# Re-pipelining of the retention chunk loop over all engines, with the V projection staged through SBUF

A Trainium2 kernel in raw Bass, reviewed for correctness before it was run.

## The reference

~~~python
import numpy as np
import jax
import jax.numpy as jnp
def _softmax(x, axis=-1):
    return jax.nn.softmax(x, axis=axis)
def _gelu(x):
    return jax.nn.gelu(x, approximate=True)
def _silu(x):
    return jax.nn.silu(x)
def _sigmoid(x):
    return jax.nn.sigmoid(x)
def _layernorm(x, axis=-1, eps=1e-05):
    m = jnp.mean(x, axis=axis, keepdims=True)
    v = jnp.var(x, axis=axis, keepdims=True)
    return (x - m) / jnp.sqrt(v + eps)
def _scatter_add(tgt, idx, src, axis=0):
    return tgt.at[idx].add(src)
def _segment_sum(src, seg, n):
    return jax.ops.segment_sum(src, seg, n)
kernel_name = 'mk_prb_d1_jaxref_r4_e9536c'
def setup_inputs(seed: int=0):
    np.random.seed(seed)
    _w = jnp.asarray
    def _L0_attn_setup():
        import jax, jax.numpy as jnp
        import numpy as np
        D_MODEL = 256
        N_HEADS = 16
        D_HEAD = D_MODEL // N_HEADS
        B, T = (2, 512)
        EPS = 1e-05
        key = jax.random.key(seed)
        ks = jax.random.split(key, 5)
        s = 1.0 / np.sqrt(D_MODEL)
        return {'x': jax.random.normal(ks[0], (B, T, D_MODEL), dtype=jnp.float32), 'W_q': jax.random.normal(ks[1], (D_MODEL, D_MODEL), dtype=jnp.float32) * s, 'W_k': jax.random.normal(ks[2], (D_MODEL, D_MODEL), dtype=jnp.float32) * s, 'W_v': jax.random.normal(ks[3], (D_MODEL, D_MODEL), dtype=jnp.float32) * s, 'W_o': jax.random.normal(ks[4], (D_MODEL, D_MODEL), dtype=jnp.float32) * s, 'gn_weight': jnp.ones((D_MODEL,), dtype=jnp.float32), 'gn_bias': jnp.zeros((D_MODEL,), dtype=jnp.float32)}
    _L0_attn_in = _L0_attn_setup()
    def _L0_ffn_setup():
        import jax, jax.numpy as jnp
        import numpy as np
        D, H, O, E, TOPK = (256, 1024, 256, 8, 2)
        B, L = (2, 512)
        ROUTE_SCALE = 1.0
        key = jax.random.key(seed)
        ks = jax.random.split(key, 7)
        gb = float(np.sqrt(6.0 / (E + D)))
        return {'x': jax.random.normal(ks[0], (B, L, D), dtype=jnp.float32), 'gate_w': jax.random.uniform(ks[1], (E, D), jnp.float32, -gb, gb), 'gate_b': jnp.zeros((E,), jnp.float32), 'w1': jax.random.normal(ks[2], (E, D, H), jnp.float32) * 0.02, 'b1': jnp.zeros((E, H), jnp.float32), 'w2': jax.random.normal(ks[3], (E, H, O), jnp.float32) * 0.02, 'b2': jnp.zeros((E, O), jnp.float32)}
    _L0_ffn_in = _L0_ffn_setup()
    _d = {'L0_attn_x': _L0_attn_in['x'], 'L0_attn_W_q': _L0_attn_in['W_q'], 'L0_attn_W_k': _L0_attn_in['W_k'], 'L0_attn_W_v': _L0_attn_in['W_v'], 'L0_attn_W_o': _L0_attn_in['W_o'], 'L0_attn_gn_weight': _L0_attn_in['gn_weight'], 'L0_attn_gn_bias': _L0_attn_in['gn_bias'], 'L0_ffn_gate_w': _L0_ffn_in['gate_w'], 'L0_ffn_gate_b': _L0_ffn_in['gate_b'], 'L0_ffn_w1': _L0_ffn_in['w1'], 'L0_ffn_b1': _L0_ffn_in['b1'], 'L0_ffn_w2': _L0_ffn_in['w2'], 'L0_ffn_b2': _L0_ffn_in['b2']}
    _x0 = _d['L0_attn_x']
    _d['L0_attn_x'] = jax.random.normal(jax.random.fold_in(jax.random.key(seed), 1), (4, 1024, 256), dtype=_x0.dtype)
    del _x0
    return _d
def reference(L0_attn_x, L0_attn_W_q, L0_attn_W_k, L0_attn_W_v, L0_attn_W_o, L0_attn_gn_weight, L0_attn_gn_bias, L0_ffn_gate_w, L0_ffn_gate_b, L0_ffn_w1, L0_ffn_b1, L0_ffn_w2, L0_ffn_b2):
    def _L0_attn_ref(x, W_q, W_k, W_v, W_o, gn_weight, gn_bias):
        import jax, jax.numpy as jnp
        import numpy as np
        D_MODEL = 256
        N_HEADS = 16
        D_HEAD = D_MODEL // N_HEADS
        B, T = (2, 512)
        EPS = 1e-05
        b, t, dm = x.shape
        h, dh = (N_HEADS, D_HEAD)
        gammas = 1.0 - 2.0 ** (-5.0 - jnp.arange(h, dtype=jnp.float32))
        q = (x @ W_q.T).reshape(b, t, h, dh)
        k = (x @ W_k.T).reshape(b, t, h, dh)
        v = (x @ W_v.T).reshape(b, t, h, dh)
        idx = jnp.arange(t)
        diff = idx[:, None] - idx[None, :]
        pow_ = jnp.maximum(diff, 0).astype(jnp.float32)
        decay = jnp.where(diff >= 0, gammas[:, None, None] ** pow_, 0.0)
        scale = jnp.sqrt(jnp.float32(dh))
        attn = jnp.einsum('bihd,bjhd->bhij', q, k) * decay[None] / scale
        y = jnp.einsum('bhij,bjhd->bihd', attn, v)
        mean = y.mean(axis=(1, 3), keepdims=True)
        var = y.var(axis=(1, 3), keepdims=True)
        yn = (y - mean) / jnp.sqrt(var + EPS)
        yn = yn.reshape(b, t, dm) * gn_weight + gn_bias
        return yn @ W_o.T
    def _L0_ffn_ref(x, gate_w, gate_b, w1, b1, w2, b2):
        import jax, jax.numpy as jnp
        import numpy as np
        D, H, O, E, TOPK = (256, 1024, 256, 8, 2)
        B, L = (2, 512)
        ROUTE_SCALE = 1.0
        Bb, Ll, Dd = x.shape
        N = Bb * Ll
        x_flat = x.reshape(N, Dd)
        logits = x_flat @ gate_w.T + gate_b
        probs = jax.nn.softmax(logits * ROUTE_SCALE, axis=-1)
        topk_vals, topk_idx = jax.lax.top_k(probs, TOPK)
        dense_gate = jnp.zeros((N, E), probs.dtype).at[jnp.arange(N)[:, None], topk_idx].set(topk_vals)
        h = jax.nn.relu(jnp.einsum('nd,edh->neh', x_flat, w1) + b1)
        y = jnp.einsum('neh,eho->neo', h, w2) + b2
        out_flat = jnp.einsum('ne,neo->no', dense_gate, y)
        return out_flat.reshape(Bb, Ll, O)
    x = L0_attn_x
    xn = _layernorm(x, axis=-1)
    x = x + _L0_attn_ref(xn, L0_attn_W_q, L0_attn_W_k, L0_attn_W_v, L0_attn_W_o, L0_attn_gn_weight, L0_attn_gn_bias) + _L0_ffn_ref(xn, L0_ffn_gate_w, L0_ffn_gate_b, L0_ffn_w1, L0_ffn_b1, L0_ffn_w2, L0_ffn_b2)
    return x
_drawn_inputs = setup_inputs
def setup_inputs(seed=0):
    import zlib
    import numpy as np
    out = dict(_drawn_inputs(seed))
    spreads = {'L0_attn_gn_weight': (1.0, 0.2),
     'L0_attn_gn_bias': (0.0, 0.1),
     'L0_ffn_gate_b': (0.0, 0.721),
     'L0_ffn_b1': (0.0, 0.474),
     'L0_ffn_b2': (0.0, 0.1)}
    factors = {}
    for name, (base, spread) in spreads.items():
        noise = np.random.default_rng([zlib.crc32(name.encode()), seed]).standard_normal(out[name].shape)
        drawn = base * np.exp(spread * noise) if base else spread * noise
        out[name] = jnp.asarray(drawn.astype(out[name].dtype))
    for name, factor in factors.items():
        out[name] = (out[name] * factor).astype(out[name].dtype)
    return out
~~~

## The kernel before

This version passed the check below.

Parts that the change does not touch are left out, as marked.

~~~python
from contextlib import ExitStack
import numpy as np
import concourse.bass as bass
from concourse import mybir
F32 = mybir.dt.float32
FR = mybir.dt.float32r
BF16 = mybir.dt.bfloat16
I32 = mybir.dt.int32
ALU = mybir.AluOpType
ACT = mybir.ActivationFunctionType
AX = mybir.AxisListType.X
P = 128
B, T, D = 4, 1024, 256
KC = D // P
NT = B * T // P
CB = T // P
H, DH = 16, 16
HP = P // DH
HB = 4
NB = H // HB
E, F = 8, 1024
FC = F // P
SLOT = 256
SJ = SLOT // P
NS = (2 * NT * P - E) // SLOT + E
NK = NT * P // SLOT
EPS = 1e-5
GRP = 4
NG = NT // GRP
BIG = 1e30
PASSES = ((0, 0), (0, 1), (1, 0))
def constants():
# ... lines 33 to 35 left out
    local = (i % P) // DH
    tab_q = gam[head][None, :] ** (i[:, None] - 64.0) / np.sqrt(DH)
    same = local[:, None] == local[None, :]
    decay = np.stack([same * (gam[c * HP + local] ** P)[:, None] for c in range(KC)], 1)
    keep = np.ones((P, NT + 1))
    keep[:, ::CB] = 0.0
    cols = {
        "ident": np.eye(P),
        "causal": (i[None, :] >= i[:, None]) * 1.0,
        "tab_q": tab_q,
        "tab_k": gam[head][None, :] ** (64.0 - i[:, None]),
        "decay": decay.reshape(P, -1),
        "group_mean": same / DH,
        "keep": keep,
        "slot_rows": np.tile(np.arange(NK) * float(SLOT), (P, 1)),
        "slot_no": np.tile(np.arange(NS) * 1.0, (P, 1)),
        "rank_low": np.tile(E - np.arange(E) * 1.0, (P, 1)),
# ... lines 53 to 77 left out
def build(nc, where, x, wq_t, wkv_t, wo_t, gn, gate_t, gate_b, w1, w2, b1, b2, const, out):
    xs_rows = nc.dram_tensor("xs_rows", [NS * SLOT, D], F32).ap()
    ys_rows = nc.dram_tensor("ys_rows", [NS * SLOT, D], F32).ap()
# ... lines 81 to 84 left out
    with ExitStack() as ctx:
        def sb(name, shape, dt=F32):
            return ctx.enter_context(nc.sbuf_tensor(name, shape, dt))
        def sem(name):
            return ctx.enter_context(nc.semaphore(name))
# ... lines 90 to 103 left out
        C = {k: cst[:, a:b] for k, (a, b) in where.items()}
# ... lines 105 to 124 left out
        fr = Arena("arena_r", 22016, FR)
        ff = Arena("arena_f", 12288, F32)
        w_raw = [ff(KC * cols) for cols in (D, 2 * D, D)]
        routing_at = ff.at
        x_raw = ff(2, GRP, D)
        x_grp = ff(2, GRP, D)
        x_grp_t = ff(2, KC, GRP * P)
        stats = sb("stats", [P, 2, GRP, 6])
        mean_var = sb("mean_var", [P, 2, GRP, 2])
        std = sb("std", [P, 2, GRP])
        rstd = sb("rstd", [P, 2, GRP])
        ff.at = routing_at
        rt = [ff(NT, E) for _ in range(6)]
        rs = sb("rs", [P, 6, NT])
        slot_expert = sb("slot_expert", [P, NS])
        re = sb("re", [P, 6, E])
        rk = sb("rk", [P, E, NK])
        rse = ff(NS, E)
        ff.at = 0
        x_chunk = [sb(f"x_chunk{i}", [P, D]) for i in range(2)]
        row_chunk = [sb(f"row_chunk{i}", [P, 2], I32) for i in range(2)]
        kq_f = ff(2, 2 * D)
        s_f = ff(NB, HB * P)
        y_f = ff(2, D)
        state_f = ff(KC, P)
        state_t = ff(KC, P)
        xt = fr(2, 2, KC * P)
        k_r = fr(2, 2, D)
        v_r = fr(2, H, 2, DH)
        kq_t = fr(2, 2, 2, KC * P)
        q_diag = fr(2, 2, KC, HP * P)
        s_r = fr(2, 2, NB, HB * P)
        state_r = fr(2, KC * P)
        y_stats = sb("y_stats", [P, KC, NT, 6])
        ff.at = fr.at = 0
        w1_raw = ff(2, KC * F)
        w2_raw = ff(2, FC * D)
        xs = ff(2, SJ, D)
        h_f = ff(2, 2 * SLOT)
        ys = ff(SJ * D)
        b1_slot = ff(2, FC)
        b2_slot = ff(2, D)
        w1_r = fr(2, 2, KC * F)
        w2_r = fr(2, 2, FC * D)
        h_r = fr(2, FC * SLOT)
        xs_r = fr(2, KC * SLOT)
        ff.at = fr.at = 0
        y_pair = [ff(2, D) for _ in range(8)]
        yn_f = ff(2, KC, 4 * P)
        x_res = ff(2, 4, D)
        out_sb = ff(2, 4, D)
        yn_r = fr(2, 2, KC, 4 * P)
        y_mv = sb("y_mv", [P, B, KC, 2])
        gn_t = sb("gn_t", [P, 8, B, KC])
        gn_ab = sb("gn_ab", [P, 2, B, 2, KC])
        ps = ctx.enter_context(nc.psum_tensor("ps", [P, 8, 512], F32))
        s = {}
        for name in (
            "consts_in wq_in wkv_in wo_in small_in w_split_h w_split_l zeroed rows_zero "
            "x_in0 x_in1 ln_stats ln_var ln_std ln_rstd ln_xg ln_t_psum ln_t_sb ln_logit_psum ln_logit ln_xn "
            "route dve_route route_exp route_mask route_psum route_done tri_done "
            "xc0 xc1 xt_psum xt_h xt_l kv_psum q_psum k_f k_h k_l v_h v_l q_f kqt_psum kqt_h kqt_l q_diag0 q_diag1 "
            "s_psum s_f s_h s_l_pool s_l_dve y_psum across_done u_psum st_t st_f st_h st_l y_f yt_psum y_t y_stats "
            "fence scat0 scat1 r_zero "
            "gn_chain gn_avg_psum gn_var gn_std gn_ab yn_f yn_h yn_l o_psum x_res_in0 x_res_in1 "
            "slot_in0 slot_in1 w1_in0 w1_in1 w2_in0 w2_in1 w1_h w1_l w2_h w2_l xst_psum xst_h xst_l "
            "h_psum h_f h_h h_l ys_psum ys_sb ys_out f_x f_a f_b out_done0 out_done1 "
            "pair0 pair1 pair2 pair3 pair4 pair5 pair6 pair7"
        ).split():
            s[name] = sem(name)
        block = ctx.enter_context(nc.Block())
        @block.sync
        def _(sp):
            sp.dma_start(cst[:], const).then_inc(s["consts_in"], 16)
            def ln_load(g, par):
                wait(sp, s["ln_xg"], g - 1)
# ... lines 201 to 215 left out
            def chunk_stage(n, par):
                wait(sp, s[f"scat{par}"], (n - par) * 16)
                wait(sp, s["xt_psum"], n - 1)
                sp.dma_start(x_chunk[par][:], xn[:, bass.ds(n, 1), :].rearrange("p a d -> p (a d)")).then_inc(s[f"xc{par}"], 16)
                sp.dma_start(row_chunk[par][:], rows2[:, bass.ds(n, 1), :].rearrange("p a d -> p (a d)")).then_inc(s[f"xc{par}"], 16)
            def queries_to_diagonal(n, par):
                wait(sp, s["s_psum"], NB * (n - 1))
                sp.wait_ge(s["kqt_h"], n + 1)
                sp.wait_ge(s["kqt_l"], n + 1)
                for h in range(HP):
                    r = slice(h * DH, (h + 1) * DH)
                    sp.dma_start(q_diag[r, par, :, :, h * P:(h + 1) * P].bitcast(F32).rearrange("p s c i -> p (s c) i"),
                                 kq_t[r, par, 1].bitcast(F32).rearrange("p s (c i) -> p (s c) i", c=KC)).then_inc(s[f"q_diag{par}"], 16)
            sp.wait_ge(s["r_zero"], 3)
            chunk_stage(0, 0)
# ... lines 231 to 281 left out
        def _(pool):
# ... lines 283 to 286 left out
            for n, dst in enumerate((wq, wkv, wo)):
                pool.wait_ge(s["w_split_h"], n + 1)
                flat = dst[:].rearrange("p s k n -> p s (k n)")
                nc.gpsimd.tensor_tensor(flat[:, 1], w_raw[n], flat[:, 0].bitcast(F32), ALU.subtract).then_inc(s["w_split_l"], 1)
            pool.wait_ge(s["rows_zero"], 16 * NS)
            def chunk_scatter(n, par):
                wait(pool, s["fence"], n)
                pool.wait_ge(s[f"xc{par}"], (n - par) * 16 + 32)
                nc.gpsimd.tensor_tensor(fence_p[:, 0:1], zero_rows[:, 0:1], zero_rows[:, 0:1], ALU.add).then_inc(s["fence"], 1)
                for k in range(2):
                    nc.gpsimd.indirect_dma_start(
                        xs_rows, bass.IndirectOffsetOnAxis(ap=row_chunk[par][:, k:k + 1], axis=0),
                        x_chunk[par][:], None).then_inc(s[f"scat{par}"], 16)
            def step(i, par):
                if within(i, NT):
                    for g in (0, 2):
                        pool.wait_ge(s["s_h"], NB * i + g + 1)
                        wait(pool, s["y_psum"], i - 1)
                        nc.gpsimd.tensor_tensor(s_r[:, par, 1, g], s_f[:, g],
                                                s_r[:, par, 0, g].bitcast(F32), ALU.subtract).then_inc(s["s_l_pool"], 1)
                if within(i + 3, NT):
                    chunk_scatter(i + 3, 1 - par)
                n, np_ = i + 1, 1 - par
                if within(n, NT):
                    pool.wait_ge(s["k_h"], n + 1)
                    nc.gpsimd.tensor_tensor(k_r[:, np_, 1], kq_f[:, np_, 0:D], k_r[:, np_, 0].bitcast(F32), ALU.subtract).then_inc(s["k_l"], 1)
                if within(i - 1, NT):
                    pool.wait_ge(s["st_h"], i)
                    nc.gpsimd.tensor_tensor(state_r[:, 1], state_f.rearrange("p c i -> p (c i)"),
                                            state_r[:, 0].bitcast(F32), ALU.subtract).then_inc(s["st_l"], 1)
            chunk_scatter(0, 0)
            run_steps(pool, -2, NT + 1, 4, 28, step)
            def slot_step(sl, par):
                for k, (raw, parts_) in enumerate(((w1_raw, w1_r), (w2_raw, w2_r))):
                    pool.wait_ge(s[f"w{k + 1}_h"], sl + 1)
                    nc.gpsimd.tensor_tensor(parts_[:, par, 1], raw[:, par], parts_[:, par, 0].bitcast(F32),
                                            ALU.subtract).then_inc(s[f"w{k + 1}_l"], 1)
            run_steps(pool, 0, NS, 2, NS - 1, slot_step)
            pool.wait_ge(s["ys_out"], 16 * NS)
            for t in range(NT):
                wait(pool, s["f_b"], t - 7)
                for k in range(2):
                    nc.gpsimd.indirect_dma_start(
                        y_pair[t % 8][:, k, :], None, ys_rows,
                        bass.IndirectOffsetOnAxis(ap=rows2[:, t, k:k + 1], axis=0)).then_inc(s[f"pair{t % 8}"], 16)
        @block.scalar
        def _(act):
# ... lines 334 to 336 left out
            def ln_copies(g, par):
                act.wait_ge(s["ln_xg"], g + 1)
                nc.scalar.activation(xn[:, bass.ds(g * GRP, GRP), :], x_grp[:, par], ACT.Copy).then_inc(s["ln_xn"], 1)
                wait(act, s["ln_logit_psum"], g - 1)
                for k in range(KC):
                    act.wait_ge(s["ln_t_psum"], KC * g + k + 1)
                    nc.scalar.activation(x_grp_t[:, par, k], ps[:, 2 * par + k, :], ACT.Copy).then_inc(s["ln_t_sb"], 1)
            def step(g, par):
                if within(g + 1, NG):
                    ln_std(g + 1, 1 - par)
                if within(g, NG):
                    ln_copies(g, par)
            act.wait_ge(s["tri_done"], 3)
            run_steps(act, -1, NG, 2, NG - 2, step)
            for n, (dst, name) in enumerate(((wq, "wq_in"), (wkv, "wkv_in"), (wo, "wo_in"))):
                act.wait_ge(s[name], 16)
                nc.scalar.activation(dst[:].rearrange("p s k n -> p s (k n)")[:, 0], w_raw[n], ACT.Copy).then_inc(s["w_split_h"], 1)
            act.wait_ge(s["route"], 1)
            nc.scalar.activation(rt[2], rt[1], ACT.Exp).then_inc(s["route_exp"], 1)
            def chunk(i, par):
                if within(i, NT):
                    for g in range(NB):
                        act.wait_ge(s["s_f"], NB * i + g + 1)
                        wait(act, s["y_psum"], i - 1)
                        nc.scalar.activation(s_r[:, par, 0, g], s_f[:, g], ACT.Copy).then_inc(s["s_h"], 1)
                n, np_ = i + 1, 1 - par
                if within(n, NT):
                    act.wait_ge(s["k_f"], n + 1)
                    wait(act, s["y_psum"], n - 1)
                    nc.scalar.activation(v_r[:, np_, :, 0], ps[:, 4, D:2 * D].rearrange("p (h d) -> p h d", h=H), ACT.Copy).then_inc(s["v_h"], 1)
                    nc.scalar.activation(k_r[:, np_, 0], kq_f[:, np_, 0:D], ACT.Copy).then_inc(s["k_h"], 1)
                    act.wait_ge(s["kqt_psum"], n + 1)
                    nc.scalar.activation(kq_t[:, np_, :, 0], ps[:, 5, :].rearrange("p (w n) -> p w n", w=2), ACT.Copy).then_inc(s["kqt_h"], 1)
                if within(i - 1, NT):
                    act.wait_ge(s["st_f"], i + 1)
                    act.wait_ge(s["across_done"], i)
                    nc.scalar.activation(state_r[:, 0], state_f.rearrange("p c i -> p (c i)"), ACT.Copy).then_inc(s["st_h"], 1)
                if within(i - 2, NT):
                    m = i - 2
                    act.wait_ge(s["yt_psum"], m + 1)
                    nc.scalar.activation(y_t[:, bass.ds(m, 1)].rearrange("p a c i -> p (a c i)"), ps[:, 6, 0:256], ACT.Copy).then_inc(s["y_t"], 1)
                if within(i + 2, NT):
                    m = i + 2
                    act.wait_ge(s["xt_psum"], m + 1)
                    wait(act, s["q_psum"], m - 1)
                    nc.scalar.activation(xt[:, par, 0], ps[:, 4, 0:256], ACT.Copy).then_inc(s["xt_h"], 1)
            run_steps(act, -2, NT + 2, 4, 28, chunk)
            def w_high(k, sl, par):
                raw, parts_ = ((w1_raw, w1_r), (w2_raw, w2_r))[k]
                act.wait_ge(s[f"w{k + 1}_in{par}"], (sl - par) * 8 + 16)
                wait(act, s["ys_psum"] if k else s["h_psum"], sl - 1 if k else FC // 2 * (sl - 1))
                nc.scalar.activation(parts_[:, par, 0], raw[:, par], ACT.Copy).then_inc(s[f"w{k + 1}_h"], 1)
            def xs_high(sl, par):
                act.wait_ge(s["xst_psum"], sl + 1)
                wait(act, s["h_psum"], FC // 2 * sl)
                nc.scalar.activation(xs_r[:, 0], ps[:, par, :], ACT.Copy).then_inc(s["xst_h"], 1)
            def slot_step(sl, par):
                for hp in range(FC // 2):
                    m = sl * (FC // 2) + hp
                    act.wait_ge(s["h_psum"], m + 1)
# ... lines 397 to 415 left out
            def norm_half(hb, par):
# ... lines 417 to 421 left out
                wait(act, s["o_psum"], (hb - 1) * 4)
                nc.scalar.activation(yn_r[:, par, 0], yn_f[:, par], ACT.Copy).then_inc(s["yn_h"], 1)
            run_steps(act, 0, 2 * B, 2, 2 * B, norm_half)
        @block.tensor
        def _(pe):
# ... lines 427 to 450 left out
                if within(g, NG):
                    ln_transposes(g, par)
            run_steps(pe, 0, NG + 1, 4, NG, ln_step)
            pe.wait_ge(s["route_mask"], 1)
            pe.wait_ge(s["tri_done"], 3)
            for k in range(2):
                last = pe.matmul(ps[:, 6 + k, 0:NT * E], ident_bf[:, k], mask_bf[:], start=True, stop=True)
            last.then_inc(s["route_psum"], 1)
            pe.wait_ge(s["w_split_h"], 3)
            pe.wait_ge(s["w_split_l"], 3)
            pe.wait_ge(s["route_done"], 1)
            pe.wait_ge(s["r_zero"], 3)
            def x_transposes(n, par):
                pe.wait_ge(s[f"xc{par}"], (n - par) * 16 + 32)
                wait(pe, s["v_l"], n)
                for k in range(KC):
                    last = pe.transpose(ps[:, 4, k * P:(k + 1) * P], x_chunk[par][:, k * P:(k + 1) * P], ident)
                last.then_inc(s["xt_psum"], 1)
            def projections(n, par):
                pe.wait_ge(s["xt_h"], n + 1)
                pe.wait_ge(s["xt_l"], n + 1)
                for m, (a, b) in enumerate(PASSES):
                    for k in range(KC):
                        last = pe.matmul(ps[:, 4, :], xt[:, par, a, k * P:(k + 1) * P], wkv[:, b, k, :],
                                         start=(m == 0 and k == 0), stop=(m == 2 and k == KC - 1))
                last.then_inc(s["kv_psum"], 1)
                wait(pe, s["kqt_h"], n)
                wait(pe, s["kqt_l"], n)
                for m, (a, b) in enumerate(PASSES):
                    for k in range(KC):
                        last = pe.matmul(ps[:, 5, 0:D], xt[:, par, a, k * P:(k + 1) * P], wq[:, b, k, :],
                                         start=(m == 0 and k == 0), stop=(m == 2 and k == KC - 1))
                last.then_inc(s["q_psum"], 1)
            def kq_transposes(n, par):
                pe.wait_ge(s["k_f"], n + 1)
                pe.wait_ge(s["q_f"], n + 1)
                for c in range(2 * KC):
                    last = pe.transpose(ps[:, 5, c * P:(c + 1) * P], kq_f[:, par, c * P:(c + 1) * P], ident)
                last.then_inc(s["kqt_psum"], 1)
            def scores(n, par):
                pe.wait_ge(s["kqt_h"], n + 1)
                pe.wait_ge(s["kqt_l"], n + 1)
                pe.wait_ge(s[f"q_diag{par}"], (n - par) * 64 + 128)
                for g in range(NB):
                    wait(pe, s["s_f"], NB * (n - 1) + g + 1 if not isinstance(n, int) or n > 0 else 0)
                    c, col = g // 2, g % 2 * HB * P
                    parts(ps[:, g, :], lambda a: kq_t[:, par, 0, a, c * P:(c + 1) * P],
                          lambda b: q_diag[:, par, b, c, col:col + HB * P], True, True).then_inc(s["s_psum"], 1)
            def across(n, par):
                wait(pe, s["st_h"], n)
                wait(pe, s["st_l"], n)
                wait(pe, s["y_f"], n)
                y_bank = ps[:, 7, :].rearrange("p (h s d) -> p h s d", h=H, s=2)
                for c in range(KC):
                    last = parts(y_bank[:, c * HP:(c + 1) * HP, 0], lambda a: kq_t[:, par, 1, a, c * P:(c + 1) * P],
                                 lambda b: state_r[:, b, c * P:(c + 1) * P], c == 0, False, skip_group_check=True)
                last.then_inc(s["across_done"], 1)
            def inside(n, par):
                pe.wait_ge(s["s_h"], NB * (n + 1))
                pe.wait_ge(s["s_l_pool"], 2 * (n + 1))
                pe.wait_ge(s["s_l_dve"], 2 * (n + 1))
                for h in range(H):
                    for a in range(2):
                        last = pe.matmul(ps[:, 7, h * 2 * DH:(h + 1) * 2 * DH],
                                         s_r[:, par, a, h // HB, h % HB * P:(h % HB + 1) * P],
                                         v_r[:, par, h].rearrange("p s d -> p (s d)"), start=False,
                                         stop=(h == H - 1 and a == 1), skip_group_check=True)
                last.then_inc(s["y_psum"], 1)
            def state_sums(n, par):
                pe.wait_ge(s["k_h"], n + 1)
                pe.wait_ge(s["k_l"], n + 1)
                pe.wait_ge(s["v_h"], n + 1)
                pe.wait_ge(s["v_l"], n + 1)
                wait(pe, s["y_t"], n - 1)
                for c in range(KC):
                    last = parts(ps[:, 6, 256 + c * P:256 + (c + 1) * P], lambda a: k_r[:, par, a, c * P:(c + 1) * P],
                                 lambda b: v_r[:, par, c * HP:(c + 1) * HP, b], c == 0, c == KC - 1, skip_group_check=True)
                last.then_inc(s["u_psum"], 1)
            def y_transposes(n, par):
                pe.wait_ge(s["y_f"], n + 1)
                wait(pe, s["y_t"], n)
                pe.wait_ge(s["st_t"], min(n + 2, NT) if isinstance(n, int) else n + 2)
                for c in range(KC):
                    last = pe.transpose(ps[:, 6, c * P:(c + 1) * P], y_f[:, par, c * P:(c + 1) * P], ident)
                last.then_inc(s["yt_psum"], 1)
            def chunk(i, par):
                if within(i, NT):
                    scores(i, par)
                if within(i + 1, NT):
                    projections(i + 1, 1 - par)
                if within(i - 1, NT):
                    across(i - 1, 1 - par)
                    state_sums(i - 1, 1 - par)
                if within(i + 1, NT):
                    kq_transposes(i + 1, 1 - par)
                if within(i - 1, NT):
                    inside(i - 1, 1 - par)
                if within(i - 2, NT):
                    y_transposes(i - 2, par)
                if within(i + 2, NT):
                    x_transposes(i + 2, par)
            run_steps(pe, -2, NT + 2, 4, 28, chunk)
            def slot_transposes(sl, par):
                pe.wait_ge(s[f"slot_in{par}"], (sl - par) * 24 + 48)
                wait(pe, s["xst_h"], sl - 1)
                wait(pe, s["xst_l"], sl - 1)
                for k in range(KC):
                    for j in range(SJ):
                        last = pe.transpose(ps[:, par, (k * SJ + j) * P:(k * SJ + j + 1) * P], xs[:, par, j, k * P:(k + 1) * P], ident)
                last.then_inc(s["xst_psum"], 1)
            def layer1(sl, par):
                pe.wait_ge(s["w1_h"], sl + 1)
                pe.wait_ge(s["w1_l"], sl + 1)
                pe.wait_ge(s["xst_h"], sl + 1)
                pe.wait_ge(s["xst_l"], sl + 1)
# ... lines 566 to 592 left out
            pe.wait_ge(s["y_t"], NT)
            pe.wait_ge(s["s_f"], NT * NB)
            slot_transposes(0, 0)
            run_steps(pe, 0, NS, 2, NS - 1, slot_step)
# ... lines 597 to 612 left out
        def _(dve):
            nc.vector.memset(eps_col[:], EPS).then_inc(s["tri_done"], 1)
            nc.vector.memset(ident_bf[:, 0], 1.0).then_inc(s["tri_done"], 1)
            dve.wait_ge(s["consts_in"], 16)
            nc.vector.tensor_tensor(ident_bf[:, 1], C["causal"], ident, ALU.subtract).then_inc(s["tri_done"], 1)
            dve.wait_ge(s["small_in"], 48)
            def ln_stats(g, par):
# ... lines 620 to 627 left out
            def ln_norm(g, par):
# ... lines 629 to 633 left out
                for t in range(GRP):
                    last = nc.vector.tensor_scalar(x_grp[:, par, t], x_raw[:, par, t], mean_var[:, par, t, 0:1], rstd[:, par, t:t + 1],
                                                   ALU.subtract, ALU.mult)
                last.then_inc(s["ln_xg"], 1)
            def ln_logit(g, par):
# ... lines 639 to 658 left out
            V = nc.vector
# ... lines 660 to 662 left out
            chained(V.tensor_reduce(peak, logits[:], AX, ALU.max))
            V.tensor_tensor(shifted, logits[:], over_e(peak), ALU.subtract).then_inc(s["route"], 1)
            def first_of_max(onehot, scores_, peak_):
                chained(V.tensor_tensor(tmp, scores_, over_e(peak_), ALU.is_equal))
                chained(V.tensor_tensor(tmp, tmp, over_t(C["rank_low"]), ALU.mult))
                chained(V.tensor_reduce(one, tmp, AX, ALU.max))
                chained(V.tensor_tensor(onehot, tmp, over_e(one), ALU.is_equal))
            first_of_max(first, logits[:], peak)
            chained(V.scalar_tensor_tensor(rest, first, -BIG, logits[:], ALU.mult, ALU.add))
            chained(V.tensor_reduce(peak, rest, AX, ALU.max))
            first_of_max(second, rest, peak)
# ... lines 674 to 677 left out
            chained(V.reciprocal(total, total))
            chained(V.tensor_tensor(probs, probs, over_e(total), ALU.mult))
            for k, onehot in enumerate((first, second)):
                chained(V.tensor_tensor(tmp, probs, onehot, ALU.mult))
                chained(V.tensor_reduce(gate2[:, :, k], tmp, AX, ALU.add))
            dve.wait_ge(s["route_psum"], 1)
# ... lines 684 to 687 left out
            chained(V.tensor_tensor_scan(upto.rearrange("p e t -> p (e t)"), tmp.rearrange("p t e -> p (t e)"),
                                         by_expert.rearrange("p e t -> p (e t)"), 0.0, ALU.mult, ALU.add))
            tokens, slots, slot_end, base, ones_e, before = (re[:, i] for i in range(6))
            last_t = upto[:, :, NT - 1]
            chained(V.memset(before[:, 0:1], 0.0))
            chained(V.tensor_copy(before[:, 1:E], last_t[:, 0:E - 1]))
            chained(V.tensor_tensor(tokens, last_t, before, ALU.subtract))
            chained(V.tensor_tensor(rk[:], tokens.unsqueeze(2).to_broadcast([P, E, NK]),
                                    C["slot_rows"].unsqueeze(1).to_broadcast([P, E, NK]), ALU.is_gt))
            chained(V.tensor_reduce(slots, rk[:], AX, ALU.add))
            chained(V.memset(ones_e, 1.0))
            chained(V.tensor_tensor_scan(slot_end, ones_e, slots, 0.0, ALU.mult, ALU.add))
            chained(V.tensor_tensor(base, slot_end, slots, ALU.subtract))
            chained(V.scalar_tensor_tensor(base, base, float(SLOT), before, ALU.mult, ALU.subtract))
            chained(V.tensor_tensor(upto, upto, by_expert, ALU.subtract))
            chained(V.tensor_tensor(upto, upto, base.unsqueeze(2).to_broadcast([P, E, NT]), ALU.add))
            chained(V.tensor_tensor(rest, ps[:, 7, 0:NT * E].rearrange("p (t e) -> p t e", t=NT),
                                    upto.rearrange("p e t -> p t e"), ALU.add))
            for k, onehot in enumerate((first, second)):
                chained(V.tensor_tensor(tmp, rest, onehot, ALU.mult))
                chained(V.tensor_reduce(rs[:, 4 + k], tmp, AX, ALU.add))
                chained(V.tensor_copy(rows2[:, :, k], rs[:, 4 + k]))
            chained(V.tensor_tensor(rse, C["slot_no"].unsqueeze(2).to_broadcast([P, NS, E]),
                                    slot_end.unsqueeze(1).to_broadcast([P, NS, E]), ALU.is_ge))
            chained(V.tensor_reduce(slot_expert[:], rse, AX, ALU.add))
            chained(V.tensor_scalar(slot_expert[:], slot_expert[:], float(E - 1), None, ALU.min))
            V.tensor_copy(expert_of[:], slot_expert[:]).then_inc(s["route_done"], 1)
            V.memset(state_f, 0.0).then_inc(s["st_f"], 1)
            def chunk(i, par):
                if within(i, NT):
                    for g in range(NB):
                        dve.wait_ge(s["s_psum"], NB * i + g + 1)
                        if g % 2 == 0:
                            wait(dve, s["s_l_pool"], 2 * (i - 1) + g // 2 + 1 if not isinstance(i, int) or i > 0 else 0)
                        V.tensor_tensor(s_f[:, g].rearrange("p (h i) -> p h i", h=HB),
                                        ps[:, g, :].rearrange("p (h i) -> p h i", h=HB),
                                        C["causal"].unsqueeze(1).to_broadcast([P, HB, P]), ALU.mult).then_inc(s["s_f"], 1)
                n, np_ = i + 1, 1 - par
                def score_low(g):
                    dve.wait_ge(s["s_h"], NB * i + g + 1)
                    wait(dve, s["y_psum"], i - 1)
                    V.tensor_tensor(s_r[:, par, 1, g], s_f[:, g], s_r[:, par, 0, g].bitcast(F32), ALU.subtract).then_inc(s["s_l_dve"], 1)
                if within(i, NT):
                    score_low(1)
                if within(n, NT):
                    dve.wait_ge(s["kv_psum"], n + 1)
                    wait(dve, s["k_l"], n - 1)
                    wait(dve, s["kqt_psum"], n - 1)
                    V.tensor_tensor(kq_f[:, np_, 0:D], ps[:, 4, 0:D], C["tab_k"], ALU.mult).then_inc(s["k_f"], 1)
                    dve.wait_ge(s["q_psum"], n + 1)
                    V.tensor_tensor(kq_f[:, np_, D:2 * D], ps[:, 5, 0:D], C["tab_q"], ALU.mult).then_inc(s["q_f"], 1)
                    dve.wait_ge(s["v_h"], n + 1)
                    wait(dve, s["y_psum"], n - 1)
                    V.tensor_tensor(v_r[:, np_, :, 1], ps[:, 4, D:2 * D].rearrange("p (h d) -> p h d", h=H),
                                    v_r[:, np_, :, 0].bitcast(F32), ALU.subtract).then_inc(s["v_l"], 1)
                if within(i - 1, NT):
                    m = i - 1
                    dve.wait_ge(s["u_psum"], m + 1)
                    dve.wait_ge(s["st_f"], m + 1)
                    V.tensor_tensor(state_t, ps[:, 6, 256:512].rearrange("p (c i) -> p c i", c=KC), state_f, ALU.add).then_inc(s["st_t"], 1)
                if within(i, NT):
                    score_low(3)
                if within(n, NT):
                    dve.wait_ge(s["kqt_h"], n + 1)
                    V.tensor_tensor(kq_t[:, np_, :, 1], ps[:, 5, :].rearrange("p (w n) -> p w n", w=2),
                                    kq_t[:, np_, :, 0].bitcast(F32), ALU.subtract).then_inc(s["kqt_l"], 1)
                if within(i - 1, NT):
                    m = i - 1
                    dve.wait_ge(s["st_t"], m + 1)
                    wait(dve, s["st_h"], m)
                    wait(dve, s["st_l"], m)
                    V.scalar_tensor_tensor(state_f, state_t, C["keep"][:, bass.ds(m + 1, 1)], decay, ALU.mult, ALU.mult).then_inc(s["st_f"], 1)
                if within(i - 3, NT):
                    m = i - 3
                    dve.wait_ge(s["y_t"], m + 1)
                    for c in range(KC):
                        V.bn_stats(y_stats[:, c, bass.ds(m, 1)].rearrange("p a k -> p (a k)"),
                                   y_t[:, bass.ds(m, 1), c].rearrange("p a i -> p (a i)")).then_inc(s["y_stats"], 1)
                if within(i + 2, NT):
                    m = i + 2
                    dve.wait_ge(s["xt_h"], m + 1)
                    wait(dve, s["q_psum"], m - 1)
                    V.tensor_tensor(xt[:, par, 1], ps[:, 4, 0:256], xt[:, par, 0].bitcast(F32), ALU.subtract).then_inc(s["xt_l"], 1)
                if within(i - 1, NT):
                    m = i - 1
                    dve.wait_ge(s["y_psum"], m + 1)
                    wait(dve, s["yt_psum"], m - 1)
                    V.tensor_reduce(y_f[:, 1 - par].rearrange("p (h d) -> p h d", h=H),
                                    ps[:, 7, :].rearrange("p (h s d) -> p h d s", h=H, s=2), AX, ALU.add).then_inc(s["y_f"], 1)
            run_steps(dve, -2, NT + 3, 4, 28, chunk)
            def xs_low(sl, par):
                dve.wait_ge(s["xst_h"], sl + 1)
                wait(dve, s["h_psum"], FC // 2 * sl)
                V.tensor_tensor(xs_r[:, 1], ps[:, par, :], xs_r[:, 0].bitcast(F32), ALU.subtract).then_inc(s["xst_l"], 1)
            def ys_copy(sl, par):
                dve.wait_ge(s["ys_psum"], sl + 1)
                wait(dve, s["ys_out"], 16 * sl)
                V.tensor_tensor(ys.rearrange("p (j d) -> p j d", j=SJ), ps[:, 6 + par, :].rearrange("p (j d) -> p j d", j=SJ),
                                b2_slot[:, par].unsqueeze(1).to_broadcast([P, SJ, D]), ALU.add).then_inc(s["ys_sb"], 1)
            def slot_step(sl, par):
                for hp in range(FC // 2):
                    m = sl * (FC // 2) + hp
                    cols = slice(hp * 2 * SLOT, (hp + 1) * 2 * SLOT)
                    dve.wait_ge(s["h_f"], m + 1)
# ... lines 792 to 795 left out
                    dve.wait_ge(s["h_h"], m + 1)
                    V.tensor_tensor(h_r[:, 1, cols], h_f[:, hp % 2], h_r[:, 0, cols].bitcast(F32), ALU.subtract).then_inc(s["h_l"], 1)
                if within(sl + 1, NS):
                    xs_low(sl + 1, 1 - par)
# ... lines 800 to 812 left out
            mean, square, head_mean, head_square, var, std_, scale_t, shift_t = (gn_t[:, k] for k in range(8))
            gn(V.tensor_tensor(square, y_mv[:, :, :, 0], y_mv[:, :, :, 0], ALU.mult))
            V.tensor_copy(mean, y_mv[:, :, :, 0]).then_inc(s["gn_chain"], 1)
            V.tensor_tensor(square, square, y_mv[:, :, :, 1], ALU.add).then_inc(s["gn_chain"], 1)
            gn_count[0] += 2
            dve.wait_ge(s["gn_avg_psum"], 1)
            gn(V.tensor_copy(gn_t[:, 2:4].rearrange("p a b c -> p (a b c)"), ps[:, 7, 0:2 * B * KC]))
            gn(V.tensor_tensor(var, head_mean, head_mean, ALU.mult))
            V.tensor_tensor(var, head_square, var, ALU.subtract).then_inc(s["gn_var"], 1)
            dve.wait_ge(s["gn_std"], 1)
            gn(V.reciprocal(std_, std_))
            gn(V.tensor_tensor(scale_t, std_, gn_sb[:, 0].unsqueeze(1).to_broadcast([P, B, KC]), ALU.mult))
            gn(V.tensor_tensor(shift_t, head_mean, scale_t, ALU.mult))
            gn(V.tensor_tensor(shift_t, gn_sb[:, 1].unsqueeze(1).to_broadcast([P, B, KC]), shift_t, ALU.subtract))
            for k, src in enumerate((scale_t, shift_t)):
                V.tensor_copy(gn_ab[:, k], src.unsqueeze(2).to_broadcast([P, B, 2, KC])).then_inc(s["gn_ab"], 1)
            def low_half(hb, par):
                dve.wait_ge(s["yn_h"], hb + 1)
                wait(dve, s["o_psum"], (hb - 1) * 4)
                V.tensor_tensor(yn_r[:, par, 1], yn_f[:, par], yn_r[:, par, 0].bitcast(F32), ALU.subtract).then_inc(s["yn_l"], 1)
            def out_half(hb, par):
                if within(hb + 1, 2 * B):
# ... lines 835 to 841 left out
                for k in range(2):
                    for t in range(4):
# ... lines 844 to 849 left out
                        V.scalar_tensor_tensor(out_sb[:, par, t], y_pair[par * 4 + t][:, k], gate2[:, bass.ds(m, 1), k], out_sb[:, par, t],
                                               ALU.mult, ALU.add).then_inc(s["f_b" if k else "f_a"], 1)
            low_half(0, 0)
            run_steps(dve, 0, 2 * B, 2, 2 * B - 2, out_half)
def kernel(L0_attn_x, L0_attn_W_q, L0_attn_W_k, L0_attn_W_v, L0_attn_W_o, L0_attn_gn_weight, L0_attn_gn_bias,
# ... lines 855 to 876 left out
    args = {k: nc.dram_tensor(k, v.shape, mybir.dt.from_np(v.dtype), kind="ExternalInput").ap() for k, v in arrays.items()}
    out = nc.dram_tensor("out", (B, T, D), F32, kind="ExternalOutput").ap()
# ... lines 879 to 882 left out
~~~

## The change

The change reorders the software-pipelined chunk loop so that each engine's queue follows the order in which its inputs become ready. Projections now run two chunks ahead, and the cross-chunk matmul `across(i, par)` moves to the end of the step before its `inside`. V is first copied from PSUM bank 4 to a double-buffered `v_f`, so the next `x_transposes` can reuse the bank without waiting for the high and low split of V. The Pool's scatter goes last in its step, and ACT and DVE interleave their score splits with the other copies.

~~~diff
--- before.py
+++ after.py
@@ -143,8 +143,9 @@
         ff.at = 0
         x_chunk = [sb(f"x_chunk{i}", [P, D]) for i in range(2)]
         row_chunk = [sb(f"row_chunk{i}", [P, 2], I32) for i in range(2)]
         kq_f = ff(2, 2 * D)
+        v_f = ff(2, D)
         s_f = ff(NB, HB * P)
         y_f = ff(2, D)
         state_f = ff(KC, P)
         state_t = ff(KC, P)
@@ -182,9 +183,9 @@
         for name in (
             "consts_in wq_in wkv_in wo_in small_in w_split_h w_split_l zeroed rows_zero "
             "x_in0 x_in1 ln_stats ln_var ln_std ln_rstd ln_xg ln_t_psum ln_t_sb ln_logit_psum ln_logit ln_xn "
             "route dve_route route_exp route_mask route_psum route_done tri_done "
-            "xc0 xc1 xt_psum xt_h xt_l kv_psum q_psum k_f k_h k_l v_h v_l q_f kqt_psum kqt_h kqt_l q_diag0 q_diag1 "
+            "xc0 xc1 xt_psum xt_h xt_l kv_psum q_psum k_f k_h k_l v_f v_h v_l q_f kqt_psum kqt_h kqt_l q_diag0 q_diag1 "
             "s_psum s_f s_h s_l_pool s_l_dve y_psum across_done u_psum st_t st_f st_h st_l y_f yt_psum y_t y_stats "
             "fence scat0 scat1 r_zero "
             "gn_chain gn_avg_psum gn_var gn_std gn_ab yn_f yn_h yn_l o_psum x_res_in0 x_res_in1 "
             "slot_in0 slot_in1 w1_in0 w1_in1 w2_in0 w2_in1 w1_h w1_l w2_h w2_l xst_psum xst_h xst_l "
@@ -303,18 +304,18 @@
                         pool.wait_ge(s["s_h"], NB * i + g + 1)
                         wait(pool, s["y_psum"], i - 1)
                         nc.gpsimd.tensor_tensor(s_r[:, par, 1, g], s_f[:, g],
                                                 s_r[:, par, 0, g].bitcast(F32), ALU.subtract).then_inc(s["s_l_pool"], 1)
-                if within(i + 3, NT):
-                    chunk_scatter(i + 3, 1 - par)
                 n, np_ = i + 1, 1 - par
                 if within(n, NT):
                     pool.wait_ge(s["k_h"], n + 1)
                     nc.gpsimd.tensor_tensor(k_r[:, np_, 1], kq_f[:, np_, 0:D], k_r[:, np_, 0].bitcast(F32), ALU.subtract).then_inc(s["k_l"], 1)
                 if within(i - 1, NT):
                     pool.wait_ge(s["st_h"], i)
                     nc.gpsimd.tensor_tensor(state_r[:, 1], state_f.rearrange("p c i -> p (c i)"),
                                             state_r[:, 0].bitcast(F32), ALU.subtract).then_inc(s["st_l"], 1)
+                if within(i + 3, NT):
+                    chunk_scatter(i + 3, 1 - par)
             chunk_scatter(0, 0)
             run_steps(pool, -2, NT + 1, 4, 28, step)
             def slot_step(sl, par):
                 for k, (raw, parts_) in enumerate(((w1_raw, w1_r), (w2_raw, w2_r))):
@@ -352,35 +353,50 @@
                 act.wait_ge(s[name], 16)
                 nc.scalar.activation(dst[:].rearrange("p s k n -> p s (k n)")[:, 0], w_raw[n], ACT.Copy).then_inc(s["w_split_h"], 1)
             act.wait_ge(s["route"], 1)
             nc.scalar.activation(rt[2], rt[1], ACT.Exp).then_inc(s["route_exp"], 1)
+            def score_high(i, par, g):
+                act.wait_ge(s["s_f"], NB * i + g + 1)
+                wait(act, s["y_psum"], i - 1)
+                nc.scalar.activation(s_r[:, par, 0, g], s_f[:, g], ACT.Copy).then_inc(s["s_h"], 1)
             def chunk(i, par):
-                if within(i, NT):
-                    for g in range(NB):
-                        act.wait_ge(s["s_f"], NB * i + g + 1)
-                        wait(act, s["y_psum"], i - 1)
-                        nc.scalar.activation(s_r[:, par, 0, g], s_f[:, g], ACT.Copy).then_inc(s["s_h"], 1)
                 n, np_ = i + 1, 1 - par
                 if within(n, NT):
+                    act.wait_ge(s["kqt_psum"], n + 1)
+                    wait(act, s["across_done"], n - 1)
+                    nc.scalar.activation(kq_t[:, np_, :, 0], ps[:, 5, :].rearrange("p (w n) -> p w n", w=2), ACT.Copy).then_inc(s["kqt_h"], 1)
+                if within(i, NT):
+                    score_high(i, par, 0)
+                    score_high(i, par, 1)
+                if within(i + 2, NT):
+                    m = i + 2
+                    act.wait_ge(s["xt_psum"], m + 1)
+                    wait(act, s["q_psum"], m - 1)
+                    nc.scalar.activation(xt[:, par, 0], ps[:, 4, 0:256], ACT.Copy).then_inc(s["xt_h"], 1)
+                if within(i, NT):
+                    score_high(i, par, 2)
+                    score_high(i, par, 3)
+                if within(n, NT):
                     act.wait_ge(s["k_f"], n + 1)
-                    wait(act, s["y_psum"], n - 1)
-                    nc.scalar.activation(v_r[:, np_, :, 0], ps[:, 4, D:2 * D].rearrange("p (h d) -> p h d", h=H), ACT.Copy).then_inc(s["v_h"], 1)
+                    wait(act, s["u_psum"], n - 1)
                     nc.scalar.activation(k_r[:, np_, 0], kq_f[:, np_, 0:D], ACT.Copy).then_inc(s["k_h"], 1)
-                    act.wait_ge(s["kqt_psum"], n + 1)
-                    nc.scalar.activation(kq_t[:, np_, :, 0], ps[:, 5, :].rearrange("p (w n) -> p w n", w=2), ACT.Copy).then_inc(s["kqt_h"], 1)
                 if within(i - 1, NT):
                     act.wait_ge(s["st_f"], i + 1)
                     act.wait_ge(s["across_done"], i)
                     nc.scalar.activation(state_r[:, 0], state_f.rearrange("p c i -> p (c i)"), ACT.Copy).then_inc(s["st_h"], 1)
+                if within(n, NT):
+                    act.wait_ge(s["v_f"], n + 1)
+                    wait(act, s["y_psum"], n - 1)
+                    nc.scalar.activation(v_r[:, np_, :, 0], v_f[:, np_].rearrange("p (h d) -> p h d", h=H), ACT.Copy).then_inc(s["v_h"], 1)
                 if within(i - 2, NT):
                     m = i - 2
                     act.wait_ge(s["yt_psum"], m + 1)
                     nc.scalar.activation(y_t[:, bass.ds(m, 1)].rearrange("p a c i -> p (a c i)"), ps[:, 6, 0:256], ACT.Copy).then_inc(s["y_t"], 1)
                 if within(i + 2, NT):
                     m = i + 2
-                    act.wait_ge(s["xt_psum"], m + 1)
-                    wait(act, s["q_psum"], m - 1)
-                    nc.scalar.activation(xt[:, par, 0], ps[:, 4, 0:256], ACT.Copy).then_inc(s["xt_h"], 1)
+                    act.wait_ge(s["k_f"], m + 1)
+                    wait(act, s["v_l"], m - 1)
+                    nc.scalar.activation(v_f[:, par], ps[:, 4, D:2 * D], ACT.Copy).then_inc(s["v_f"], 1)
             run_steps(act, -2, NT + 2, 4, 28, chunk)
             def w_high(k, sl, par):
                 raw, parts_ = ((w1_raw, w1_r), (w2_raw, w2_r))[k]
                 act.wait_ge(s[f"w{k + 1}_in{par}"], (sl - par) * 8 + 16)
@@ -461,9 +477,9 @@
             pe.wait_ge(s["route_done"], 1)
             pe.wait_ge(s["r_zero"], 3)
             def x_transposes(n, par):
                 pe.wait_ge(s[f"xc{par}"], (n - par) * 16 + 32)
-                wait(pe, s["v_l"], n)
+                wait(pe, s["v_f"], n)
                 for k in range(KC):
                     last = pe.transpose(ps[:, 4, k * P:(k + 1) * P], x_chunk[par][:, k * P:(k + 1) * P], ident)
                 last.then_inc(s["xt_psum"], 1)
             def projections(n, par):
@@ -533,23 +549,23 @@
                 for c in range(KC):
                     last = pe.transpose(ps[:, 6, c * P:(c + 1) * P], y_f[:, par, c * P:(c + 1) * P], ident)
                 last.then_inc(s["yt_psum"], 1)
             def chunk(i, par):
+                if within(i + 1, NT):
+                    kq_transposes(i + 1, 1 - par)
                 if within(i, NT):
                     scores(i, par)
-                if within(i + 1, NT):
-                    projections(i + 1, 1 - par)
+                if within(i + 2, NT):
+                    x_transposes(i + 2, par)
                 if within(i - 1, NT):
-                    across(i - 1, 1 - par)
                     state_sums(i - 1, 1 - par)
-                if within(i + 1, NT):
-                    kq_transposes(i + 1, 1 - par)
-                if within(i - 1, NT):
                     inside(i - 1, 1 - par)
                 if within(i - 2, NT):
                     y_transposes(i - 2, par)
                 if within(i + 2, NT):
-                    x_transposes(i + 2, par)
+                    projections(i + 2, par)
+                if within(i, NT):
+                    across(i, par)
             run_steps(pe, -2, NT + 2, 4, 28, chunk)
             def slot_transposes(sl, par):
                 pe.wait_ge(s[f"slot_in{par}"], (sl - par) * 24 + 48)
                 wait(pe, s["xst_h"], sl - 1)
@@ -713,68 +729,68 @@
             chained(V.tensor_scalar(slot_expert[:], slot_expert[:], float(E - 1), None, ALU.min))
             V.tensor_copy(expert_of[:], slot_expert[:]).then_inc(s["route_done"], 1)
             V.memset(state_f, 0.0).then_inc(s["st_f"], 1)
             def chunk(i, par):
+                n, np_ = i + 1, 1 - par
+                def score_low(g):
+                    dve.wait_ge(s["s_h"], NB * i + g + 1)
+                    wait(dve, s["y_psum"], i - 1)
+                    V.tensor_tensor(s_r[:, par, 1, g], s_f[:, g], s_r[:, par, 0, g].bitcast(F32), ALU.subtract).then_inc(s["s_l_dve"], 1)
+                if within(n, NT):
+                    dve.wait_ge(s["kqt_h"], n + 1)
+                    wait(dve, s["across_done"], n - 1)
+                    V.tensor_tensor(kq_t[:, np_, :, 1], ps[:, 5, :].rearrange("p (w n) -> p w n", w=2),
+                                    kq_t[:, np_, :, 0].bitcast(F32), ALU.subtract).then_inc(s["kqt_l"], 1)
                 if within(i, NT):
                     for g in range(NB):
                         dve.wait_ge(s["s_psum"], NB * i + g + 1)
                         if g % 2 == 0:
                             wait(dve, s["s_l_pool"], 2 * (i - 1) + g // 2 + 1 if not isinstance(i, int) or i > 0 else 0)
                         V.tensor_tensor(s_f[:, g].rearrange("p (h i) -> p h i", h=HB),
                                         ps[:, g, :].rearrange("p (h i) -> p h i", h=HB),
                                         C["causal"].unsqueeze(1).to_broadcast([P, HB, P]), ALU.mult).then_inc(s["s_f"], 1)
-                n, np_ = i + 1, 1 - par
-                def score_low(g):
-                    dve.wait_ge(s["s_h"], NB * i + g + 1)
-                    wait(dve, s["y_psum"], i - 1)
-                    V.tensor_tensor(s_r[:, par, 1, g], s_f[:, g], s_r[:, par, 0, g].bitcast(F32), ALU.subtract).then_inc(s["s_l_dve"], 1)
+                if within(i + 2, NT):
+                    m = i + 2
+                    dve.wait_ge(s["xt_h"], m + 1)
+                    wait(dve, s["q_psum"], m - 1)
+                    V.tensor_tensor(xt[:, par, 1], ps[:, 4, 0:256], xt[:, par, 0].bitcast(F32), ALU.subtract).then_inc(s["xt_l"], 1)
                 if within(i, NT):
                     score_low(1)
-                if within(n, NT):
-                    dve.wait_ge(s["kv_psum"], n + 1)
-                    wait(dve, s["k_l"], n - 1)
-                    wait(dve, s["kqt_psum"], n - 1)
-                    V.tensor_tensor(kq_f[:, np_, 0:D], ps[:, 4, 0:D], C["tab_k"], ALU.mult).then_inc(s["k_f"], 1)
-                    dve.wait_ge(s["q_psum"], n + 1)
-                    V.tensor_tensor(kq_f[:, np_, D:2 * D], ps[:, 5, 0:D], C["tab_q"], ALU.mult).then_inc(s["q_f"], 1)
-                    dve.wait_ge(s["v_h"], n + 1)
-                    wait(dve, s["y_psum"], n - 1)
-                    V.tensor_tensor(v_r[:, np_, :, 1], ps[:, 4, D:2 * D].rearrange("p (h d) -> p h d", h=H),
-                                    v_r[:, np_, :, 0].bitcast(F32), ALU.subtract).then_inc(s["v_l"], 1)
                 if within(i - 1, NT):
                     m = i - 1
                     dve.wait_ge(s["u_psum"], m + 1)
                     dve.wait_ge(s["st_f"], m + 1)
                     V.tensor_tensor(state_t, ps[:, 6, 256:512].rearrange("p (c i) -> p c i", c=KC), state_f, ALU.add).then_inc(s["st_t"], 1)
-                if within(i, NT):
-                    score_low(3)
-                if within(n, NT):
-                    dve.wait_ge(s["kqt_h"], n + 1)
-                    V.tensor_tensor(kq_t[:, np_, :, 1], ps[:, 5, :].rearrange("p (w n) -> p w n", w=2),
-                                    kq_t[:, np_, :, 0].bitcast(F32), ALU.subtract).then_inc(s["kqt_l"], 1)
-                if within(i - 1, NT):
-                    m = i - 1
                     dve.wait_ge(s["st_t"], m + 1)
                     wait(dve, s["st_h"], m)
                     wait(dve, s["st_l"], m)
                     V.scalar_tensor_tensor(state_f, state_t, C["keep"][:, bass.ds(m + 1, 1)], decay, ALU.mult, ALU.mult).then_inc(s["st_f"], 1)
+                if within(i, NT):
+                    score_low(3)
                 if within(i - 3, NT):
                     m = i - 3
                     dve.wait_ge(s["y_t"], m + 1)
                     for c in range(KC):
                         V.bn_stats(y_stats[:, c, bass.ds(m, 1)].rearrange("p a k -> p (a k)"),
                                    y_t[:, bass.ds(m, 1), c].rearrange("p a i -> p (a i)")).then_inc(s["y_stats"], 1)
-                if within(i + 2, NT):
-                    m = i + 2
-                    dve.wait_ge(s["xt_h"], m + 1)
-                    wait(dve, s["q_psum"], m - 1)
-                    V.tensor_tensor(xt[:, par, 1], ps[:, 4, 0:256], xt[:, par, 0].bitcast(F32), ALU.subtract).then_inc(s["xt_l"], 1)
                 if within(i - 1, NT):
                     m = i - 1
                     dve.wait_ge(s["y_psum"], m + 1)
                     wait(dve, s["yt_psum"], m - 1)
                     V.tensor_reduce(y_f[:, 1 - par].rearrange("p (h d) -> p h d", h=H),
                                     ps[:, 7, :].rearrange("p (h s d) -> p h d s", h=H, s=2), AX, ALU.add).then_inc(s["y_f"], 1)
+                if within(n, NT):
+                    dve.wait_ge(s["v_h"], n + 1)
+                    V.tensor_tensor(v_r[:, np_, :, 1], v_f[:, np_].rearrange("p (h d) -> p h d", h=H),
+                                    v_r[:, np_, :, 0].bitcast(F32), ALU.subtract).then_inc(s["v_l"], 1)
+                if within(i + 2, NT):
+                    m = i + 2
+                    dve.wait_ge(s["kv_psum"], m + 1)
+                    wait(dve, s["k_l"], m - 1)
+                    wait(dve, s["kqt_psum"], m - 1)
+                    V.tensor_tensor(kq_f[:, par, 0:D], ps[:, 4, 0:D], C["tab_k"], ALU.mult).then_inc(s["k_f"], 1)
+                    dve.wait_ge(s["q_psum"], m + 1)
+                    V.tensor_tensor(kq_f[:, par, D:2 * D], ps[:, 5, 0:D], C["tab_q"], ALU.mult).then_inc(s["q_f"], 1)
             run_steps(dve, -2, NT + 3, 4, 28, chunk)
             def xs_low(sl, par):
                 dve.wait_ge(s["xst_h"], sl + 1)
                 wait(dve, s["h_psum"], FC // 2 * sl)
~~~

## The check

The check is the build for the chip, then a run in the instruction-level simulator with its race detector on. The run must end, and the outputs must be finite and agree with the reference within bounds. The ways it can end:

A. it passes
B. a data race: two accesses to the same memory (SBUF, PSUM or DRAM) that nothing orders, a PSUM bank conflict among them
C. a semaphore race: a wait that different increments can meet, or an increment or clear that is not ordered with a wait and can change what the wait sees
D. deadlock or hang: instructions wait on each other for ever, whether the build finds the cycle, the simulator stops, or the run times out
E. NaN or inf turns up in an output or on the way
F. wrong values: finite, but they differ from the reference by more than the check allows
G. a read of memory that was never written or still holds another tile's data, or an access out of bounds
H. the build refuses the kernel: no space, an operand or instruction that the hardware rules do not allow, or a check of the builder such as low-precision accumulation
I. the chip stops the program with an error

## The review, before the run

The main risks are a cross-engine cycle from the new order, a lost WAR guard, and the shifted arena layout.

**Cycles.** For step i the dependencies run as follows.
- `kq_transposes(i+1)` needs `k_f` and `q_f` from DVE step i-1. ACT `kqt_h` follows it, then DVE `kqt_l`.
- `scores(i)` uses the split made in step i-1. `s_f`, `s_h` and both score lows follow.
- `x_transposes(i+2)` waits for `v_f >= i+2`, which ACT reaches at the end of step i-1. `xt_h`, `xt_l` and `projections(i+2)` follow.
- `state_sums(i-1)` leads to `st_t`, `st_f`, `st_h`, `st_l` and then `across(i)`.
- `inside(i-1)` leads to `y_f(i-1)`, which `across(i)` also awaits.
- `k_f(i+2)` follows the projection, and `v_f(i+2)` follows `k_f`.

No step needs a later step. The Pool scatter only moves behind work that does not depend on it.

**Ends of the loop.** Step -2 stages chunk 0, and its guards are non-positive. `across(0)` uses the zeroed `state_r` behind `r_zero`. `st_f` reaches 1+32=33, and the last ACT wait is `i + 1` = 33 at i=32. `across_done` reaches 32 in step 31. `min(n + 2, NT)` still caps `st_t`.

**Bank 4.** The chain is transposes, `xt_h`, `xt_l`, projection, DVE `k_f`, ACT `v_f`, next transposes. ACT waits for `k_f` before reading V, so ACT and DVE never read the bank together. `wait(pe, s["v_f"], n)` covers both readers.

**Bank 5.** `projections` waits for `kqt_h` and `kqt_l` of the previous chunk, and the transposes wait for `q_f`.

**Bank 6.** `state_sums(i-1)` overwrites the sum that `st_t(i-2)` read. `across(i-1)`, earlier on PE, waited for `st_h >= i-1`, which follows `st_t(i-2)`. `y_t` and `st_t` guard the other half.

**Bank 7.** `across(i)` waits for `y_f >= i`. The `start` clear and the later accumulation keep their order, and nothing between them touches the bank.

**SBUF reuse.**
- `kq_t`: `across_done >= n-1` means `across(n-2)` finished. `scores(n-2)` and its awaited `q_diag` DMAs precede it.
- `k_r`: `u_psum >= n-1` covers `state_sums(n-2)`.
- `v_r`: `v_h` waits for `y_psum >= n-1`. The wait dropped from `v_l` is implied by `v_h`, and by the DVE wait before `y_f`.
- `v_f`: `v_l >= m-1` covers both readers of chunk m-2.
- `kq_f`: `k_l` and `kqt_psum >= m-1` are right for the new index m=i+2.
- `state_r`: `across_done >= i` and the chain through `st_l` hold.

**Shapes and numerics.** `v_f[:, par]` is [P, 256], viewed as [P, 16, 16] against `v_r`. The fp32 staging copy leaves the values of the split unchanged. One semaphore is added.

**Arena.** The phase grows from 4096 to 4608 of 12288 floats. `state_f` moves to 4096..4352, over `x_grp`. The DVE memset follows the routing exp on ACT and the routing matmul on PE, so the older reads are over. `v_f` at 1024..1536 lies over `wkv` raw data, and PE waited for `w_split_l` 3 first.

**Least trusted place.** `state_f` and `state_t` formerly lay in 3584..4096, inside `w1_raw[:, 1]`. They now lie in 4096..4608, inside `w2_raw[:, 0]`. The loads of the slot weights and their waits are not shown. If the first w2 load were issued without waiting for the last `st_l`, it would race with the Pool's final read of `state_f`. The earlier version already needed such a wait before `w1_raw[:, 1]`, and also waits on `kq_f` and `s_f` before slot 0. A common wait ahead of all slot loads is the likeliest form, and it would still cover the new layout.

Chances: A 0.69, B 0.19, C 0.02, D 0.04, E 0.01, F 0.02, G 0.01, H 0.02, I 0.00.

Forecast: A

## The result

The version passed the check.

## Which parts matter

Each of these was run through the same check:

- the change without its part at lines 307 to 369 (from `if within(i + 3, NT):`) of the kernel before: deadlocked ("DeadlockException: Deadlock detected! / simulate(): machine quiescent with 32 timeline(s) still parked — deadlock: /   core 0 I-115: parked on SemWait { wait: SyncWait { sync_type: semaphore, id: 143, ant_name: Some("kqt_h"), wait_mode: sem_ge_imm, wait_value: Some(1), wait_reg: None }, receive_overhead_ns: 0 }")
- the change without its part at lines 717 to 755 (from `if within(i, NT):`) of the kernel before: deadlocked ("DeadlockException: Deadlock detected! / simulate(): machine quiescent with 51 timeline(s) still parked — deadlock: /   core 0 I-115: parked on SemWait { wait: SyncWait { sync_type: semaphore, id: 143, ant_name: Some("kqt_h"), wait_mode: sem_ge_imm, wait_value: Some(1), wait_reg: None }, receive_overhead_ns: 0 }")
- the change without its part at lines 760 to 777 (from `if within(i - 3, NT):`) of the kernel before: failed with a data race ("RaceCondition: Single-core race (core 0) / WRITE(arena_r) without proper synchronization with prior op WRITE(arena_r) which is DVE instruction #171, but this WRITE is only synchronized with DVE instructions through #169. / Prior Instruction I-4157 : DVE TensorTensor wait:S[xt_h]>=1 out=[dt.float32r@arena_r_set+256:[[22016, 128], [1, 256]]] in=[dt.float32@ps_set+2048:[[4096, 128], [1, 256]], dt.float32@arena_r_set:[[22016, 128], [1, 256]]] op=AluOpType.subtract  update:S[xt_l]++1")

## Why

The pass covers the change as a whole, in the simulator. Why each place holds is read from the printed lines.

**Bank 4.** The chain for one chunk is: PE transposes, ACT `xt_h`, DVE `xt_l`, PE projection, DVE `k_f`, ACT `v_f`, next transposes. `act.wait_ge(s["k_f"], m + 1)` puts ACT's read of V after the projection and after DVE's read of K. `wait(pe, s["v_f"], n)` therefore covers both readers. The Trainium skill, page "PSUM — Partial Sum Buffer", counts two engines reading one bank and quadrant at once as a collision, so that ACT wait also keeps the two reads apart. Dropping it would remove both guarantees (not run).

**Why V needs the staging buffer.** Suppose the PE wait had stayed on `v_l`. In step -1, PE reaches `x_transposes(1)`, which would wait for `v_l` of chunk 0. DVE issues that `v_l` late in step -1, after `xt_l` of chunk 1. That `xt_l` waits for ACT `xt_h` of chunk 1, which waits for `x_transposes(1)`. The waiter would sit ahead of its own supplier (not run). With `v_f`, the supplier is the last ACT copy of step -2.

**`v_f` itself.** It has two halves. `wait(act, s["v_l"], m - 1)` lets chunk m overwrite chunk m-2 only after `v_l` of m-2, which had waited for `v_h` of m-2. ACT reads back its own write behind `act.wait_ge(s["v_f"], n + 1)`.

**`v_r`.** `wait(act, s["y_psum"], n - 1)` holds the overwrite until `inside(n - 2)` is done. `v_l` waits for `v_h`, so the `y_psum` wait removed from DVE is implied.

**`across(i)` in step i.** It waits for `st_h`, `st_l` and `y_f` to reach i. ACT, Pool and DVE all reach that count in step i, and of this step's PE work their own waits lead back to `state_sums(i-1)` or `inside(i-1)`, while the instructions ahead of them in their queues also need `kq_transposes(i+1)`, `scores(i)` and `x_transposes(i+2)`. All of these are earlier on PE. `inside(i)` follows in step i+1, and only banks 5, 0 to 3, 4 and 6 are written between, so bank 7's `start` is not disturbed.

**`kq_t`.** The new `across_done` waits are an explicit guard. By PE order, `kqt_psum` of chunk n already follows `across(n-2)`, so they look redundant (not run).

**What the partial runs show.** They show parts that depend on each other, and do not test single guards.
- Restoring lines 307 to 369 brings back ACT text without an `xt_h` copy, while the old `xt_h` copy at the end of `chunk` stays replaced by the `v_f` copy. Nothing then increments `xt_h`. `projections(0)` cannot start, and `kqt_h` never reaches the parked value 1.
- Restoring lines 717 to 755 removes the moved `xt_l`, and its old copy, further down, stays deleted. The same chain stops.
- Restoring lines 760 to 777 keeps the new `xt_l` and brings back the old one. Both write `xt[:, 0, 1]` in step -2. The report names offset 256 of `arena_r` and `wait:S[xt_h]>=1`, which fits chunk 0. The later write is not printed. If it is the restored copy, the only other write of those bytes in step -2, the detector does not take queue order on DVE as ordering two writes.

**Not settled.** No run removes `v_f`, the `k_f` wait, the `across_done` waits or the Pool move alone. The slot loads that later reuse `state_f` (now 4096..4352, inside `w2_raw[:, 0]`) are in lines left out. The pass says only that no race was reported there.

## On a chip

The check ran only in the simulator, so nothing shown settles the behaviour on a chip or whether the new order is faster. By the Trainium skill, page "PSUM — Partial Sum Buffer", a bank collision on hardware raises an error and can corrupt data. The bank 4 argument above, read from the code, rests on the `k_f` wait holding there too.

## The review in hindsight

The forecast was right. The deciding step was "`x_transposes(i+2)` waits for `v_f >= i+2`, which ACT reaches at the end of step i-1", together with "ACT waits for `k_f` before reading V". Those two place the supplier of the PE wait one step earlier and separate the readers of bank 4. The reuse distances for `v_f`, `v_r`, `k_r` and `kq_f` were counted correctly, and so was the arena shift.

One argument was thinner than its conclusion. "No step needs a later step" excludes only cycles that reach forward. A cycle can lie inside one step: a `v_l` wait in `x_transposes` would block in step -1, on work of that same step. The list of dependencies also leaves out `v_h(i+1)` and `v_l(i+1)`, which need `inside(i-1)` from the same PE step. Placing these on the ACT, DVE and PE queues shows that the order holds. The review did not write that out.

The least trusted place, the reuse of `state_f` by the slot loads, depended on lines left out, and the pass shows no fault there.

## What to carry to other kernels

When instructions move within a software pipeline, list for each wait the supplier's position in its own queue, within the same step as well as across steps. Check that every semaphore still has exactly the intended producer: two of the partial runs stopped because a moved copy had vanished, and one raced because it appeared twice. Order two DVE writes of the same bytes with a wait or an explicit drain as well, since the race report suggests that the detector does not accept DVE queue order. When a PSUM bank is freed earlier by a staging copy, make that copy wait for the bank's other reader.
